# A change to a kernel

A Trainium2 kernel in Tile for eight cores. Each change is traced through the code before it is run; then its result is given, and at the end why.

## The inputs

From the reference program:

~~~python
kernel_name = 'mk_seq_preln_d1_jaxref_r8_6cd500'
~~~

The reference program's inputs, by name, type and shape, before any split over the cores:

~~~text
L0_attn_x: bfloat16 [4, 512, 256]
L0_attn_Wq: bfloat16 [256, 256]
L0_attn_Wk: bfloat16 [256, 256]
L0_attn_Wv: bfloat16 [256, 256]
L0_attn_Wo: bfloat16 [256, 256]
L0_attn_lq1: bfloat16 [8]
L0_attn_lk1: bfloat16 [8]
L0_attn_lq2: bfloat16 [8]
L0_attn_lk2: bfloat16 [8]
L0_ffn_router_weight: bfloat16 [16, 256]
L0_ffn_e_bias: bfloat16 [16]
L0_ffn_w_up: bfloat16 [16, 256, 128]
L0_ffn_w_down: bfloat16 [16, 128, 256]
L0_ffn_shared_up: bfloat16 [256, 512]
L0_ffn_shared_down: bfloat16 [512, 256]
~~~

## The kernel

This version passes the check below.

~~~python
import math
import ml_dtypes
import numpy as np
import concourse.bass as bass
import concourse.tile as tile
from concourse import mybir
from concourse.libnrt import PhysicalAddress, get_dma_mask_from_physical, logical_to_physical_core_id
BF = mybir.dt.bfloat16
F32 = mybir.dt.float32
I16 = mybir.dt.int16
ALU = mybir.AluOpType
AF = mybir.ActivationFunctionType
AX = mybir.AxisListType
LAMBDA_INIT = 0.8 - 0.6 * math.exp(-0.3 * 12)
EPS = 1e-5
N_WARM = 8
PE_, ACT_, DVE_ = mybir.EngineType.PE, mybir.EngineType.Activation, mybir.EngineType.DVE
def route(k, node, logical):
    first = logical - logical % 8
    phys = [logical_to_physical_core_id(first + r, node, trn_type="TRN2") for r in range(8)]
    masks = []
    for p in phys:
        free = get_dma_mask_from_physical(p, phys[0])
        masks.append(sum(1 << e for e in range(16) if free >> e & 1))
    rank = logical % 8
    assert phys[rank] == k % 128
    return rank, PhysicalAddress.from_phys(phys[0]), masks[rank], sum(m.bit_count() for m in masks)
def input_shard_spec():
    return {"L0_attn_x": (("core_a", "core_b"), None, None)}
def _mask_table():
    k = np.arange(128)[:, None]
    i = np.arange(64)[None, :]
    big = np.float32(3.3895e38)
    return np.stack([np.where(k <= 2 * i + h, big, np.float32(0)) for h in range(2)]).astype(np.float32)
def _slow_mask_table():
    i = np.arange(128)[:, None]
    k = np.arange(512)[None, :] - 256
    return np.stack([np.where(k <= 2 * i + h, 0.0, -3e38) for h in range(2)]).astype(np.float32)
SAFE_SCORE = 60.0
SAFE_ROW = (SAFE_SCORE / (8 ** -0.5 * 256 * 1.02)) ** 2 / 8
def kernel(tc, ins, outs):
    nc = tc.nc
    out = outs[0]
    x = ins["L0_attn_x"]
    pid = nc.partition_id()
    h = pid % 2
    mask_dram = nc.inline_tensor(_mask_table(), name="mask_tab")
    hv = np.zeros((128, 8), np.float32)
    for p in range(128):
        hv[p, (p % 32) // 8] = 8 ** -0.5
        hv[p, 4 + p // 32] = 1.0
    blk = np.kron(np.eye(16, dtype=np.float32), np.ones((8, 8), np.float32))
    blk_dram = nc.inline_tensor(blk, name="blk_tab")
    slow_mask_dram = nc.inline_tensor(_slow_mask_table().astype(ml_dtypes.bfloat16), name="slow_mask_tab")
    hv_dram = nc.inline_tensor(hv, name="hv_tab")
    tie_dram = nc.inline_tensor((-np.arange(16) * 2.0 ** -22).astype(ml_dtypes.bfloat16)[None], name="tie_tab")
    from contextlib import ExitStack
    with ExitStack() as es:
        cst = es.enter_context(tc.sbuf_pool(name="cst", bufs=1))
        wk = es.enter_context(tc.sbuf_pool(name="wk", bufs=2))
        pp = es.enter_context(tc.sbuf_pool(name="pp", bufs=8))
        psc = es.enter_context(tc.psum_pool(name="psc", bufs=2))
        ppo = es.enter_context(tc.psum_pool(name="ppo", bufs=2))
        pms = es.enter_context(tc.psum_pool(name="pms", bufs=2))
        nc.scalar.preload_act_table_set("natural_log_exp_and_others")
        zt = cst.tile([128, 512], BF, name="zt")
        nc.vector.memset(zt[:], 0.0)
        pz_ = psc.tile([128, 512], F32, name="sc")
        for i in range(N_WARM):
            nc.tensor.matmul(pz_[:], lhsT=zt[:, 0:128], rhs=zt[:], start=True, stop=True)
        xt = cst.tile([128, 4, 256], BF, name="xt")
        xv = x[0].rearrange("(t p) d -> p t d", p=128)
        nc.sync.dma_start(out=xt[:, 0:2], in_=xv[:, 0:2])
        nc.scalar.dma_start(out=xt[:, 2:4], in_=xv[:, 2:4])
        def load_w(name, eng, rows, cols):
            t = cst.tile([128, rows // 128, cols], BF, name=name)
            eng.dma_start(out=t[:], in_=ins[name].rearrange("(k p) c -> p k c", p=128))
            return t
        wq = load_w("L0_attn_Wq", nc.sync, 256, 256)
        wkk = load_w("L0_attn_Wk", nc.scalar, 256, 256)
        hvt = cst.tile([128, 8], F32, name="hvt")
        nc.sync.dma_start(out=hvt[:], in_=hv_dram[:])
        blkt = cst.tile([128, 128], F32, name="blkt")
        nc.scalar.dma_start(out=blkt[:], in_=blk_dram[:])
        wv = load_w("L0_attn_Wv", nc.sync, 256, 256)
        lv = cst.tile([128, 4, 8], BF, name="lv")
        for i, n in enumerate(("L0_attn_lq1", "L0_attn_lk1", "L0_attn_lq2", "L0_attn_lk2")):
            nc.sync.dma_start(out=lv[:, i], in_=ins[n][:].partition_broadcast(128))
        rw = cst.tile([16, 256], BF, name="rw")
        nc.sync.dma_start(out=rw[:], in_=ins["L0_ffn_router_weight"][:, :])
        bias = cst.tile([1, 2, 16], BF, name="bias")
        nc.sync.dma_start(out=bias[:, 0], in_=ins["L0_ffn_e_bias"][:].unsqueeze(0))
        nc.sync.dma_start(out=bias[:, 1], in_=tie_dram[:])
        cm = cst.tile([128, 512], BF, name="cm")
        nc.sync.dma_start(out=cm[:], in_=slow_mask_dram[bass.ds(h, 1)].rearrange("o q k -> (o q) k"))
        ident = cst.tile([128, 128], BF, name="ident")
        nc.gpsimd.memset(ident[:], 1.0)
        nc.gpsimd.affine_select(
            out=ident[:], in_=ident[:], pattern=[[-1, 128]], compare_op=ALU.is_equal,
            fill=0.0, base=0, channel_multiplier=1,
        )
        ones1 = cst.tile([128, 1], BF, name="ones1")
        nc.vector.memset(ones1[:], 1.0)
        epst = cst.tile([128, 1], F32, name="epst")
        nc.vector.memset(epst[:], EPS)
        lnli = cst.tile([128, 1], F32, name="lnli")
        nc.vector.memset(lnli[:], math.log(1.0 - LAMBDA_INIT))
        mask = cst.tile([128, 64], BF, name="mask")
        nc.gpsimd.dma_start(out=mask[:], in_=mask_dram[bass.ds(h, 1)].rearrange("o k i -> (o k) i"))
        VA = cst.tile([128, 4, 16, 17], BF, name="VA")
        nc.gpsimd.memset(VA[:, :, :, 16:17], 1.0)
        PZ = []
        for i in range(2):
            pz = cst.tile([128, 16, 128], BF, name=f"PZ{i}")
            nc.gpsimd.memset(pz[:, :, 0:64], 0.0)
            PZ.append(pz)
        wup = cst.tile([128, 2, 20, 128], BF, name="wup")
        wupv = ins["L0_ffn_w_up"].rearrange("e (k p) i -> p k e i", p=128)
        wo = load_w("L0_attn_Wo", nc.sync, 256, 256)
        for k in range(2):
            nc.sync.dma_start(out=wup[:, k, 0:16], in_=wupv[:, k])
        nc.sync.dma_start(
            out=wup[:, :, 16:20].rearrange("p k e i -> p k (e i)"),
            in_=ins["L0_ffn_shared_up"].rearrange("(k p) i -> p k i", p=128),
        )
        wdn = cst.tile([128, 20, 256], BF, name="wdn")
        nc.sync.dma_start(out=wdn[:, 0:16], in_=ins["L0_ffn_w_down"].rearrange("e i d -> i e d"))
        nc.sync.dma_start(
            out=wdn[:, 16:20], in_=ins["L0_ffn_shared_down"].rearrange("(e i) d -> i e d", i=128)
        )
        xq = cst.tile([128, 2, 256], BF, name="xq")
        xqv = x[0].rearrange("(u p hh) d -> u p hh d", u=2, hh=2)
        for u in range(2):
            nc.gpsimd.dma_start(out=xq[:, u], in_=xqv[u][:, bass.ds(h, 1)].rearrange("p o d -> p (o d)"))
        every = cst.tile([128, 2, 8, 256], BF, name="every")
        def init_every():
            nc.sync.dma_start(
                out=every[:].rearrange("p u (a b) d -> p (u a) (b d)", b=2),
                in_=S0.x2T[:].rearrange("p s k q -> p (s k q)").unsqueeze(1).to_broadcast([128, 8, 512]),
            )
        xT = cst.tile([128, 2, 512], BF, name="xT")
        KT = cst.tile([128, 2, 512], BF, name="KT")
        KM = cst.tile([128, 2, 4, 512], BF, name="KM")
        nc.gpsimd.memset(KM[:, :, :, 256:512], 0.0)
        QM = cst.tile([128, 2, 4, 256], BF, name="QM")
        mv1 = cst.tile([128, 4, 2], F32, name="mv1")
        ln1 = cst.tile([128, 4], F32, name="ln1")
        rs1 = cst.tile([128, 4], F32, name="rs1")
        st1 = cst.tile([128, 4, 6], F32, name="st1")
        def p_stats(t):
            nc.vector.bn_stats(out=st1[:, t], in_=xt[:, t])
        def p_rstd(u):
            for t in (2 * u, 2 * u + 1):
                nc.vector.bn_aggr(out=mv1[:, t], in_=st1[:, t])
            s = slice(2 * u, 2 * u + 2)
            nc.scalar.activation(out=ln1[:, s], in_=mv1[:, s, 1], func=AF.Ln, bias=epst[:])
            nc.scalar.activation(out=rs1[:, s], in_=ln1[:, s], func=AF.Exp, scale=-0.5)
        def p_xhat(u):
            xh = wk.tile([128, 2, 256], BF, name="xh")
            for t in range(2):
                tt = 2 * u + t
                nc.vector.tensor_scalar(
                    out=xh[:, t], in0=xt[:, tt], scalar1=mv1[:, tt, 0:1], scalar2=rs1[:, tt : tt + 1],
                    op0=ALU.subtract, op1=ALU.mult,
                )
            return xh
        def p_T(xh, pt):
            for t in range(2):
                for k in range(2):
                    nc.tensor.transpose(
                        pt[:, k, 128 * t : 128 * t + 128], xh[:, t, 128 * k : 128 * k + 128], ident[:]
                    )
        xTd = xT[:].rearrange("p k (i hh) -> p k i hh", hh=2)
        def p_k(u, c, pk):
            for k in range(2):
                nc.tensor.matmul(
                    pk, lhsT=wkk[:, k, 128 * c : 128 * c + 128], rhs=xT[:, k, 256 * u : 256 * u + 256],
                    start=(k == 0), stop=(k == 1),
                )
        def p_q(u, c, pq):
            for k in range(2):
                nc.tensor.matmul(
                    pq, lhsT=wq[:, k, 128 * c : 128 * c + 128],
                    rhs=xTd[:, k, 128 * u : 128 * u + 128, bass.ds(h, 1)],
                    start=(k == 0), stop=(k == 1),
                )
        def p_q_masked(u, c, pq):
            nc.vector.tensor_tensor(
                out=QM[:, c, :, 128 * u : 128 * u + 128], in0=pq.unsqueeze(1).to_broadcast([128, 4, 128]),
                in1=hvt[:, 0:4].unsqueeze(2).to_broadcast([128, 4, 128]), op=ALU.mult,
            )
        def p_v(u, eng):
            pv = pms.tile([128, 2, 256], F32, name="ms")
            for t in range(2):
                for k in range(2):
                    nc.tensor.matmul(
                        pv[:, t], lhsT=xT[:, k, 256 * u + 128 * t : 256 * u + 128 * t + 128],
                        rhs=wv[:, k], start=(k == 0), stop=(k == 1),
                    )
            eng(out=VA[:, 2 * u : 2 * u + 2, :, 0:16], in_=pv[:].rearrange("p t (v e) -> p t v e", e=16))
        gq_ = []
        grow = cst.tile([128, 2], F32, name="grow")
        def unsafe_scores():
            pg = psc.tile([128, 2, 2, 128], F32, name="sc")
            for i, w in enumerate((wq, wkk)):
                for c in range(2):
                    for k in range(2):
                        cs = slice(128 * c, 128 * c + 128)
                        nc.tensor.matmul(
                            pg[:, i, c], lhsT=w[:, k, cs], rhs=w[:, k, cs], start=(k == 0), stop=(k == 1)
                        )
            gq = cst.tile([128, 2, 128], F32, name="gq")
            nc.vector.tensor_tensor(
                out=gq[:], in0=pg[:, 0], in1=blkt[:].unsqueeze(1).to_broadcast([128, 2, 128]), op=ALU.mult
            )
            gk = cst.tile([128, 2, 128], F32, name="gk")
            nc.scalar.copy(out=gk[:], in_=pg[:, 1])
            nc.gpsimd.tensor_tensor(out=gq[:], in0=gq[:], in1=gk[:], op=ALU.mult)
            gq_.append(gq)
        flag = cst.tile([1, 1], mybir.dt.int32, name="flag")
        over = cst.tile([128, 2], BF, name="over")
        def flag_rows():
            nc.vector.tensor_reduce(out=grow[:], in_=gq_[0][:], axis=AX.X, op=ALU.add)
            nc.vector.tensor_scalar(out=over[:], in0=grow[:], scalar1=SAFE_ROW, scalar2=None, op0=ALU.is_gt)
        def set_flag():
            pf = pms.tile([1, 2], F32, name="ms")
            nc.tensor.matmul(pf[:], lhsT=ones1[:], rhs=over[:], start=True, stop=True)
            with nc.allow_low_precision("a count of at most 256, exact in int32"):
                nc.vector.tensor_reduce(out=flag[:], in_=pf[:], axis=AX.X, op=ALU.add)
        with tc.manual_schedule(engines={PE_, ACT_, DVE_}):
            p_stats(0)
            p_stats(1)
            p_rstd(0)
            p_stats(2)
            p_stats(3)
            xh0 = p_xhat(0)
            pt0 = pms.tile([128, 2, 256], BF, name="ms")
            p_T(xh0, pt0)
            p_rstd(1)
            nc.vector.tensor_copy(out=xT[:, :, 0:256], in_=pt0[:])
            unsafe_scores()
            pk0 = pms.tile([128, 256], F32, name="ms")
            pq0 = ppo.tile([128, 128], F32, name="po")
            p_k(0, 0, pk0[:])
            p_q(0, 0, pq0[:])
            for r in range(4):
                nc.scalar.activation(
                    out=KM[:, 0, r, 0:256], in_=pk0[:], func=AF.Copy, scale=hvt[:, 4 + r : 5 + r],
                )
            p_q_masked(0, 0, pq0[:])
            xh1 = p_xhat(1)
            pk1 = pms.tile([128, 256], F32, name="ms")
            pq1 = ppo.tile([128, 128], F32, name="po")
            p_k(0, 1, pk1[:])
            p_q(0, 1, pq1[:])
            p_q_masked(0, 1, pq1[:])
            flag_rows()
            nc.vector.tensor_copy(out=KT[:, 1, 0:256], in_=pk1[:])
            for r in range(4):
                nc.vector.tensor_scalar(
                    out=KM[:, 1, r, 0:256], in0=KT[:, 1, 0:256], scalar1=hvt[:, 4 + r : 5 + r], scalar2=None,
                    op0=ALU.mult,
                )
        def prep1():
            pt1 = ppo.tile([128, 2, 256], BF, name="po")
            p_T(xh1, pt1)
            nc.vector.tensor_copy(out=xT[:, :, 256:512], in_=pt1[:])
            p_v(0, nc.vector.tensor_copy)
            yield
            pq = ppo.tile([128, 2, 128], F32, name="po")
            pk = pms.tile([128, 2, 256], F32, name="ms")
            for c in range(2):
                p_q(1, c, pq[:, c])
            for c in range(2):
                p_k(1, c, pk[:, c])
            nc.vector.tensor_copy(out=KT[:, :, 256:512], in_=pk[:])
            p_q_masked(1, 0, pq[:, 0])
            for r in range(4):
                rs_ = slice(32 * r, 32 * r + 32)
                nc.gpsimd.tensor_copy(out=KM[rs_, :, r, 256:512], in_=KT[rs_, :, 256:512])
            p_q_masked(1, 1, pq[:, 1])
            yield
            p_v(1, nc.vector.tensor_copy)
        att_s = cst.tile([128, 2, 16, 16], F32, name="att_s")
        ss_s = cst.tile([128, 2, 16], F32, name="ss_s")
        def guarded_attention():
            sl = cst.tile([128, 2, 32, 16], F32, name="sl")
            KMg = KM[:].rearrange("p c r k -> p (c r) k")
            with tc.For_i(0, 8, 1) as g:
                for u in range(2):
                    nk = 256 * (u + 1)
                    for v in range(4):
                        ps = pms.tile([128, 512], F32, name="ms")
                        nc.tensor.matmul(
                            ps[:, 0:nk],
                            lhsT=QM[:, bass.ds(g // 4, 1), v, 128 * u : 128 * u + 128].rearrange("p o q -> p (o q)"),
                            rhs=KMg[:, bass.ds(g, 1), 0:nk].rearrange("p o k -> p (o k)"), start=True, stop=True,
                        )
                        sm = wk.tile([128, 512], F32, name="sm")
                        nc.vector.tensor_tensor(
                            out=sm[:, 0:nk], in0=ps[:, 0:nk], in1=cm[:, 512 - nk : 512], op=ALU.add
                        )
                        nm = wk.tile([128, 1], F32, name="nm")
                        nc.vector.tensor_reduce(out=nm[:], in_=sm[:, 0:nk], axis=AX.X, op=ALU.max)
                        nc.vector.tensor_scalar(out=nm[:], in0=nm[:], scalar1=-1.0, scalar2=None, op0=ALU.mult)
                        pe = wk.tile([128, 512], BF, name="pe")
                        nc.scalar.activation(out=pe[:, 0:nk], in_=sm[:, 0:nk], func=AF.Exp, bias=nm[:])
                        ptr = pms.tile([128, 4, 128], BF, name="ms")
                        for kb in range(nk // 128):
                            nc.tensor.transpose(ptr[:, kb], pe[:, 128 * kb : 128 * kb + 128], ident[:])
                        pT = wk.tile([128, 4, 128], BF, name="pT")
                        nc.vector.tensor_copy(out=pT[:, 0 : nk // 128], in_=ptr[:, 0 : nk // 128])
                        pos = pms.tile([128, 17], F32, name="ms")
                        for kb in range(nk // 128):
                            nc.tensor.matmul(
                                pos[:], lhsT=pT[:, kb],
                                rhs=VA[:, kb, bass.ds(2 * g + v // 2, 1)].rearrange("p o e -> p (o e)"),
                                start=(kb == 0), stop=(kb == nk // 128 - 1),
                            )
                        rc = wk.tile([128, 1], F32, name="rc")
                        nc.vector.reciprocal(out=rc[:], in_=pos[:, 16:17])
                        nc.vector.tensor_scalar(
                            out=sl[:, u, bass.ds(4 * g + v, 1)].rearrange("p o e -> p (o e)"), in0=pos[:, 0:16],
                            scalar1=rc[:, 0:1], scalar2=None, op0=ALU.mult,
                        )
            for u in range(2):
                sv = sl[:, u].rearrange("p (a s) e -> p a s e", s=2)
                nc.vector.scalar_tensor_tensor(
                    out=att_s[:, u], in0=sv[:, :, 1], scalar=nlam[:, 0:1], in1=sv[:, :, 0], op0=ALU.mult, op1=ALU.add,
                )
                ssq = wk.tile([128, 16, 16], F32, name="ssq")
                nc.vector.tensor_tensor(out=ssq[:], in0=att_s[:, u], in1=att_s[:, u], op=ALU.mult)
                nc.vector.tensor_reduce(out=ss_s[:, u], in_=ssq[:], axis=AX.X, op=ALU.add)
        def take_guarded(u):
            with tc.If(unsafe_dve > 0, preferred_fallthrough_block=False):
                nc.vector.tensor_copy(
                    out=att[:, u].rearrange("p a e -> p (a e)"), in_=att_s[:, u].rearrange("p a e -> p (a e)")
                )
                nc.vector.tensor_copy(out=rms_ss[:, u], in_=ss_s[:, u])
        nlam = cst.tile([128, 1], F32, name="nlam")
        wrT = cst.tile([128, 2, 16], BF, name="wrT")
        biast = cst.tile([128, 16], F32, name="biast")
        tie = cst.tile([128, 16], F32, name="tie")
        ones_row = cst.tile([1, 128], BF, name="ones_row")
        nc.vector.memset(ones_row[:], 1.0)
        def lam_const():
            lp = cst.tile([128, 2, 8], F32, name="lp")
            lvv = lv[:].rearrange("p (a b) e -> p a b e", b=2)
            nc.gpsimd.tensor_tensor(out=lp[:], in0=lvv[:, :, 0], in1=lvv[:, :, 1], op=ALU.mult)
            ls = cst.tile([128, 2], F32, name="ls")
            nc.vector.tensor_reduce(out=ls[:], in_=lp[:], axis=AX.X, op=ALU.add)
            le = cst.tile([128, 2], F32, name="le")
            nc.scalar.activation(out=le[:], in_=ls[:], func=AF.Exp)
            nc.vector.scalar_tensor_tensor(
                out=nlam[:], in0=le[:, 1:2], scalar=-LAMBDA_INIT, in1=le[:, 0:1],
                op0=ALU.add, op1=ALU.subtract,
            )
        def router_consts():
            pr = pms.tile([128, 2, 16], BF, name="ms")
            for k in range(2):
                nc.tensor.transpose(pr[:, k], rw[:, 128 * k : 128 * k + 128], ident[0:16, 0:16])
            nc.vector.tensor_scalar(out=wrT[:], in0=pr[:], scalar1=-1.0, scalar2=None, op0=ALU.mult)
            pb = pms.tile([128, 2, 16], F32, name="ms")
            for i in range(2):
                nc.tensor.matmul(pb[:, i], lhsT=ones_row[:], rhs=bias[:, i], start=True, stop=True)
            nc.vector.tensor_copy(out=tie[:], in_=pb[:, 1])
            nc.vector.tensor_tensor(out=biast[:], in0=pb[:, 0], in1=tie[:], op=ALU.add)
        rms_ss = cst.tile([128, 2, 16], F32, name="rms_ss")
        att = cst.tile([128, 2, 16, 16], F32, name="att")
        y = cst.tile([128, 2, 256], BF, name="y")
        def apply_mask(ap, n, pool):
            m = mask[:].unsqueeze(1).to_broadcast([128, n, 64])
            if not pool:
                nc.vector.tensor_tensor(out=ap, in0=ap, in1=m, op=ALU.min)
            else:
                i = ap.bitcast(I16)
                nc.gpsimd.tensor_tensor(out=i, in0=i, in1=m.bitcast(I16), op=ALU.min)
        class Half:
            def __init__(self, u, c, order, norms):
                self.u, self.c, self.po = u, c, None
                self.units = [Unit(self, kb, rp) for kb, rp in order]
                self.left = [sum(1 for t in self.units if t.rp in (None, rp)) for rp in range(2)]
                self.norms = norms
            def norm(self, rp, n):
                u, c, po = self.u, self.c, self.po
                hs = slice(8 * rp, 8 * rp + n)
                rec = wk.tile([128, n], F32, name="rec")
                nc.vector.reciprocal(out=rec[:], in_=po[:, hs, 16])
                on = wk.tile([128, n, 16], F32, name="on")
                nc.vector.tensor_tensor(
                    out=on[:], in0=po[:, hs, 0:16],
                    in1=rec[:].unsqueeze(2).to_broadcast([128, n, 16]), op=ALU.mult,
                )
                onv = on[:].rearrange("p (a s) e -> p a s e", s=2)
                vs = slice(8 * c + 4 * rp, 8 * c + 4 * rp + n // 2)
                av = att[:, u, vs]
                nc.vector.scalar_tensor_tensor(
                    out=av, in0=onv[:, :, 1], scalar=nlam[:, 0:1], in1=onv[:, :, 0],
                    op0=ALU.mult, op1=ALU.add,
                )
                sq = wk.tile([128, n // 2, 16], F32, name="sq")
                nc.vector.tensor_tensor(out=sq[:], in0=av, in1=av, op=ALU.mult)
                nc.vector.tensor_reduce(out=rms_ss[:, u, vs], in_=sq[:], axis=AX.X, op=ALU.add)
        class Unit:
            def __init__(self, half, kb, rp):
                self.half, self.kb, self.rp = half, kb, rp
                self.masked = kb >= 2 * half.u
                self.delay = 2
                if self.masked:
                    self.delay = (3 if half.u == 0 else 5) if rp is None else 4 if half.u == 1 else 2
            def scores(self):
                u, c, kb = self.half.u, self.half.c, self.kb
                ks = slice(128 * kb, 128 * kb + 128)
                if self.rp is None:
                    ps = psc.tile([128, 4, 4, 64], F32, name="sc")
                    for r in range(4):
                        nc.tensor.matmul(
                            ps[:, r], lhsT=KM[:, c, r, ks], rhs=QM[:, c, :, 128 * u + 64 : 128 * u + 128],
                            start=True, stop=True,
                        )
                    self.P = PZ[c]
                    P = self.P[:, :, 64:128]
                    nc.scalar.activation(out=P, in_=ps[:].rearrange("p r v q -> p (r v) q"), func=AF.Exp)
                    apply_mask(P, 16, u == 1 or c == 0)
                else:
                    ps = psc.tile([128, 2, 512], F32, name="sc")
                    for rr in range(2):
                        nc.tensor.matmul(
                            ps[:, rr], lhsT=KM[:, c, 2 * self.rp + rr, ks],
                            rhs=QM[:, c, :, 128 * u : 128 * u + 128], start=True, stop=True,
                        )
                    self.P = pp.tile([128, 8, 128], BF, name="P")
                    nc.scalar.activation(
                        out=self.P[:].rearrange("p a q -> p (a q)"),
                        in_=ps[:].rearrange("p a n -> p (a n)"), func=AF.Exp,
                    )
                    if self.masked:
                        apply_mask(self.P[:, :, 0:64], 8, u == 1)
            def pv(self):
                H = self.half
                first = H.po is None
                if first:
                    H.po = ppo.tile([128, 16, 17], F32, name="po")
                rps = (0, 1) if self.rp is None else (self.rp,)
                for rp in rps:
                    for j in range(8):
                        hd = 8 * rp + j
                        nc.tensor.matmul(
                            H.po[:, hd], lhsT=self.P[:, hd if self.rp is None else j],
                            rhs=VA[:, self.kb, 8 * H.c + hd // 2],
                            start=first, stop=True, skip_group_check=True,
                        )
                        first = False
                    H.left[rp] -= 1
                if H.u == H.c == 1:
                    for rp in range(2):
                        if H.left[rp] == 0 and rp not in H.norms:
                            H.norms.append(rp)
                            H.norm(rp, 8)
                elif H.left == [0, 0]:
                    H.norm(0, 16)
        def att_scale(u):
            lnr = wk.tile([128, 16], F32, name="lnr")
            nc.scalar.activation(out=lnr[:], in_=rms_ss[:, u], func=AF.Ln, scale=1.0 / 16, bias=epst[:])
            rr_ = wk.tile([128, 16], F32, name="rr_")
            nc.scalar.activation(out=rr_[:], in_=lnr[:], func=AF.Exp, scale=-0.5, bias=lnli[:])
            an = wk.tile([128, 16, 16], BF, name="an")
            nc.vector.tensor_tensor(
                out=an[:], in0=att[:, u], in1=rr_[:].unsqueeze(2).to_broadcast([128, 16, 16]), op=ALU.mult
            )
            return an
        class St:
            pass
        def post_a(S, u):
            S.u = u
            S.tail = u == 1
            pool, tag = pms, "ms"
            take_guarded(u)
            an = att_scale(u)
            anf = an[:].rearrange("p v e -> p (v e)")
            yield
            pa = pool.tile([128, 2, 128], BF, name=tag)
            for k in range(2):
                nc.tensor.transpose(pa[:, k], anf[:, 128 * k : 128 * k + 128], ident[:])
            aT = wk.tile([128, 2, 128], BF, name="aT")
            nc.vector.tensor_copy(out=aT[:], in_=pa[:])
            yield
            pw = pool.tile([128, 256], F32, name=tag)
            for k in range(2):
                nc.tensor.matmul(pw[:], lhsT=aT[:, k], rhs=wo[:, k], start=(k == 0), stop=(k == 1))
            x1 = S.x1 = wk.tile([128, 256], F32, name="x1")
            nc.vector.tensor_tensor(out=x1[:], in0=pw[:], in1=xq[:, u], op=ALU.add)
            st = wk.tile([128, 6], F32, name="st")
            mv = wk.tile([128, 2], F32, name="mv")
            nc.vector.bn_stats(out=st[:], in_=x1[:])
            nc.vector.bn_aggr(out=mv[:], in_=st[:])
            xh = wk.tile([128, 2, 256], BF, name="x2hl")
            nc.vector.tensor_scalar(out=xh[:, 0], in0=x1[:], scalar1=mv[:, 0:1], scalar2=None, op0=ALU.subtract)
            nc.vector.scalar_tensor_tensor(
                out=xh[:, 1], in0=x1[:], scalar=mv[:, 0:1], in1=xh[:, 0], op0=ALU.subtract, op1=ALU.subtract,
            )
            ln = wk.tile([128, 1], F32, name="ln")
            nc.scalar.activation(out=ln[:], in_=mv[:, 1:2], func=AF.Ln, bias=epst[:])
            rs = wk.tile([128, 1], F32, name="rs")
            nc.scalar.activation(out=rs[:], in_=ln[:], func=AF.Exp, scale=-0.5)
            rs2 = S.rs2 = wk.tile([128, 1], F32, name="rs2")
            nc.scalar.activation(out=rs2[:], in_=ln[:], func=AF.Exp, scale=-1.0)
            x2T = S.x2T = wk.tile([128, 2, 2, 128], BF, name="x2T")
            yield
            px = pool.tile([128, 2, 2, 128], BF, name=tag)
            for s in range(2):
                if s == 1:
                    yield
                for k in range(2):
                    nc.tensor.transpose(px[:, s, k], xh[:, s, 128 * k : 128 * k + 128], ident[:])
                if S.tail and s == 0:
                    nc.scalar.copy(out=x2T[:, s], in_=px[:, s])
                else:
                    nc.vector.tensor_copy(out=x2T[:, s], in_=px[:, s])
            yield
            plg = pool.tile([128, 16], F32, name=tag)
            for i, (s, k) in enumerate(((0, 0), (0, 1), (1, 0), (1, 1))):
                nc.tensor.matmul(plg[:], lhsT=x2T[:, s, k], rhs=wrT[:, k], start=(i == 0), stop=(i == 3))
            ex = wk.tile([128, 16], F32, name="ex")
            nc.scalar.activation(out=ex[:], in_=plg[:], func=AF.Exp, scale=rs[:, 0:1])
            scr = wk.tile([128, 16], F32, name="scr")
            nc.vector.tensor_scalar(out=ex[:], in0=ex[:], scalar1=1.0, scalar2=None, op0=ALU.add)
            nc.vector.reciprocal(out=scr[:], in_=ex[:])
            s8 = wk.tile([128, 4, 2, 4], F32, name="s8")
            nc.vector.tensor_tensor(
                out=s8[:], in0=scr[:].rearrange("p (g o e) -> p g o e", g=4, o=1).to_broadcast([128, 4, 2, 4]),
                in1=biast[:].rearrange("p (g o e) -> p g o e", g=4, o=1).to_broadcast([128, 4, 2, 4]), op=ALU.add,
            )
            s8f = s8[:].rearrange("p g o e -> p g (o e)")
            prs = wk.tile([128, 4, 2, 4], F32, name="prs")
            for d in range(2):
                nc.vector.tensor_tensor(
                    out=prs[:, :, d], in0=s8f[:, :, 0:4], in1=s8f[:, :, 1 + d : 5 + d], op=ALU.add
                )
            gs = wk.tile([128, 8], F32, name="gs")
            nc.gpsimd.memset(gs[:, 4:8], -1e30)
            nc.vector.tensor_reduce(
                out=gs[:, 0:4], in_=prs[:].rearrange("p g d e -> p g (d e)"), axis=AX.X, op=ALU.max
            )
            g8 = wk.tile([128, 8], F32, name="g8")
            nc.vector.max(out=g8[:], in_=gs[:])
            ms_ = wk.tile([128, 4, 4], F32, name="ms_")
            nc.vector.scalar_tensor_tensor(
                out=ms_[:], in0=gs[:, 0:4].unsqueeze(2).to_broadcast([128, 4, 4]), scalar=g8[:, 1:2],
                in1=s8f[:, :, 0:4], op0=ALU.is_ge, op1=ALU.mult,
            )
            msf = ms_[:].rearrange("p a b -> p (a b)")
            nc.vector.tensor_tensor(out=msf, in0=msf, in1=tie[:], op=ALU.add)
            m8 = wk.tile([128, 8], F32, name="m8")
            nc.vector.max(out=m8[:], in_=msf)
            cb = S.cb = wk.tile([128, 16], BF, name="cb")
            den = wk.tile([128, 1], F32, name="den")
            nc.vector.scalar_tensor_tensor(
                out=cb[:], in0=msf, scalar=m8[:, 1:2], in1=scr[:], op0=ALU.is_ge, op1=ALU.mult,
                accum_out=den[:],
            )
            w = S.w = wk.tile([128, 1], F32, name="w")
            nc.vector.tensor_scalar(out=den[:], in0=den[:], scalar1=1e-20, scalar2=None, op0=ALU.add)
            nc.vector.reciprocal(out=den[:], in_=den[:])
            nc.vector.tensor_tensor(out=w[:], in0=den[:], in1=rs2[:], op=ALU.mult)
            S.done = True
        def post_up(S):
            tail = S.tail
            pd = S.pd = ppo.tile([128, 2, 256], F32, name="po")
            n_g = 8 if tail else 4
            S.acts = []
            for e0, n in [(16, 4)] + [(e0, n_g) for e0 in range(0, 16, n_g)]:
                yield
                ph = psc.tile([128, n, 128], F32, name="sc")
                for e in range(n):
                    for k in range(2):
                        nc.tensor.matmul(
                            ph[:, e], lhsT=wup[:, k, e0 + e], rhs=S.x2T[:, 0, k],
                            start=(k == 0), stop=(k == 1),
                        )
                r = wk.tile([128, n, 128], BF, name="r", bufs=6)
                q = wk.tile([128, n, 128], BF, name="q", bufs=6)
                nc.scalar.activation(out=r[:], in_=ph[:], func=AF.Relu)
                if tail and e0 != 16:
                    nc.scalar.activation(out=q[:], in_=r[:], func=AF.Square)
                else:
                    (nc.vector if tail else nc.gpsimd).tensor_tensor(out=q[:], in0=r[:], in1=r[:], op=ALU.mult)
                if e0 == 16:
                    for e in range(4):
                        nc.tensor.matmul(
                            pd[:, 1], lhsT=q[:, e], rhs=wdn[:, 16 + e], start=(e == 0), stop=(e == 3),
                            skip_group_check=True,
                        )
                    x1s = S.x1s = wk.tile([128, 256], F32, name="x1s")
                    nc.vector.scalar_tensor_tensor(
                        out=x1s[:], in0=pd[:, 1], scalar=S.rs2[:, 0:1], in1=S.x1[:], op0=ALU.mult, op1=ALU.add,
                    )
                else:
                    S.acts += [(e1, q[:, e1 - e0 : e1 - e0 + 4]) for e1 in range(e0, e0 + n_g, 4)]
        def post_down(S):
            for e1, q in S.acts:
                pool, tag = (pms, "ms") if S.tail else (psc, "sc")
                pc = pool.tile([128, 4, 128], F32, name=tag)
                for e in range(4):
                    nc.tensor.matmul(
                        pc[:, e], lhsT=S.cb[:, e1 + e : e1 + e + 1].to_broadcast([128, 128]), rhs=ident[:],
                        start=True, stop=True,
                    )
                a = wk.tile([128, 4, 128], BF, name="a")
                if not S.tail or e1 >= 4:
                    cbt = wk.tile([128, 4, 128], BF, name="cbt")
                    nc.scalar.copy(out=cbt[:], in_=pc[:])
                    nc.vector.tensor_tensor(out=a[:], in0=q, in1=cbt[:], op=ALU.mult)
                else:
                    nc.vector.tensor_tensor(out=a[:], in0=q, in1=pc[:], op=ALU.mult)
                for e in range(4):
                    nc.tensor.matmul(
                        S.pd[:, 0], lhsT=a[:, e], rhs=wdn[:, e1 + e], start=False,
                        stop=(e1 + e == 15), skip_group_check=True,
                    )
            nc.vector.scalar_tensor_tensor(
                out=y[:, S.u], in0=S.pd[:, 0], scalar=S.w[:, 0:1], in1=S.x1s[:], op0=ALU.mult, op1=ALU.add,
            )
        F = lambda kb: [(kb, 0), (kb, 1)]
        halves = [
            Half(0, 0, F(0) + [(1, None)], []),
            Half(0, 1, [(1, None)] + F(0), []),
            Half(1, 0, F(1) + [(3, None)] + F(2) + F(0), []),
            Half(1, 1, [(3, None)] + F(2) + F(1) + F(0), []),
        ]
        units = [t for H in halves for t in H.units]
        S0, S1 = St(), St()
        p1, a0, u0 = prep1(), post_a(S0, 0), post_up(S0)
        unsafe_dve = None
        def guard():
            nonlocal unsafe_dve
            unsafe = nc.values_load(flag[0:1, 0:1], min_val=0, max_val=256)
            unsafe_dve = nc.values_load(flag[0:1, 0:1], engines=[DVE_], min_val=0, max_val=256)
            with tc.If(unsafe > 0, preferred_fallthrough_block=False):
                guarded_attention()
        steps = {
            0: [p1], 1: [p1], 2: [lam_const], 3: [p1], 4: [set_flag], 5: [guard], 7: [a0], 9: [router_consts], 12: [a0], 13: [a0], 16: [a0], 17: [a0], 18: [a0, init_every],
        }
        done = set()
        def emit_pv(i):
            for H in halves:
                for t in H.units:
                    j = units.index(t)
                    if j not in done and j + t.delay <= i:
                        done.add(j)
                        t.pv()
                if any(units.index(t) not in done for t in H.units):
                    break
        with tc.manual_schedule(engines={PE_}):
            for i, t in enumerate(units):
                t.scores()
                emit_pv(i)
                for f in steps.get(i, []):
                    if callable(f):
                        f()
                    else:
                        next(f, None)
            emit_pv(1000)
        for f in (p1, a0):
            for _ in f:
                pass
        for _ in post_a(S1, 1):
            pass
        for _ in u0:
            pass
        post_down(S0)
        for _ in post_up(S1):
            pass
        post_down(S1)
        ov = out.rearrange("b (u p hh) d -> u p b (hh d)", u=2, hh=2)
        with tc.collective(replica_groups=[list(range(8))], shared_outs=[every[:]], sems=2) as cc:
            for u in range(2):
                for arm in tc.SwitchCoreId([mybir.EngineType.Pool], n=256):
                    rank, root, mask_, total = route(int(arm), arm.node_id_4, arm.logical)
                    cc.remote_dma(
                        every[:, u, rank], y[:, u], remote_sem=cc.sems[u], pid=root.pnc,
                        routing_id=root.rid, dma_engine_mask=mask_,
                    )
                    if rank == 0:
                        cc.wait_inc(cc.sems[u], total, acquire=[every[:, u]])
            for u in range(2):
                (nc.sync, nc.scalar)[u].dma_start(
                    out=ov[u], in_=every[:, u].rearrange("p (b hh) d -> p b (hh d)", hh=2)
                )
~~~

## The check

Each version is built for the chip and then run in the instruction-level simulator with its race detector on. The run must end, and the outputs must be finite and agree with the reference within bounds. A version can fail by a data race, a semaphore race, a deadlock, NaN or inf, wrong values, a read of memory that it has not written, or a refusal by the build. The simulator fills memory that was never written with NaN and refuses most reads of bytes that still belong to an earlier tile. Tile gives a tile its slot at its first write; tiles of one tag take their slots in the order in which the code first writes them, while other ready work may be reordered; a deadlock over slots is found when the kernel is built. The race detector takes semaphore waits and drains, with what follows from them, as order. Queue order serves between TensorE's matmuls and transposes, except in the row-tile case below; on another engine it does not order a compute instruction's write after an earlier compute instruction's read, whatever the distance. It also counts as data races, when nothing orders them, two engines on one PSUM bank and 32-partition quadrant, reads included; two matmuls from different row tiles of one tiling mode into one bank and quadrant; and two Pool instructions in which different Q7 cores both read or both write the same 16 partitions, the cores being counted from each operand's start partition. A wait on an engine's compute instruction covers its earlier compute instructions. Most reads of SBUF or PSUM bytes last written under another tensor's name are refused, padding included.

## Change 1, to the kernel above

~~~diff
--- before.py
+++ after.py
@@ -31,13 +31,16 @@
     k = np.arange(128)[:, None]
     i = np.arange(64)[None, :]
     big = np.float32(3.3895e38)
-    return np.stack([np.where(k <= 2 * i + h, big, np.float32(0)) for h in range(2)]).astype(np.float32)
+    keep = [k <= 2 * i + h for h in range(2)]
+    tab = [np.stack([np.where(m, big, 0), np.where(m, 0, -3e38)], axis=1) for m in keep]
+    return np.stack(tab).astype(ml_dtypes.bfloat16)
 def _slow_mask_table():
     i = np.arange(128)[:, None]
     k = np.arange(512)[None, :] - 256
     return np.stack([np.where(k <= 2 * i + h, 0.0, -3e38) for h in range(2)]).astype(np.float32)
 SAFE_SCORE = 60.0
 SAFE_ROW = (SAFE_SCORE / (8 ** -0.5 * 256 * 1.02)) ** 2 / 8
+SAFE_BITS = int(np.float32(SAFE_ROW).view(np.int32))
 def kernel(tc, ins, outs):
     nc = tc.nc
     out = outs[0]
@@ -105,8 +108,9 @@
         nc.vector.memset(epst[:], EPS)
         lnli = cst.tile([128, 1], F32, name="lnli")
         nc.vector.memset(lnli[:], math.log(1.0 - LAMBDA_INIT))
-        mask = cst.tile([128, 64], BF, name="mask")
-        nc.gpsimd.dma_start(out=mask[:], in_=mask_dram[bass.ds(h, 1)].rearrange("o k i -> (o k) i"))
+        masks = cst.tile([128, 2, 64], BF, name="masks")
+        nc.gpsimd.dma_start(out=masks[:], in_=mask_dram[bass.ds(h, 1)].rearrange("o k s i -> (o k) s i"))
+        mask = masks[:, 0]
         VA = cst.tile([128, 4, 16, 17], BF, name="VA")
         nc.gpsimd.memset(VA[:, :, :, 16:17], 1.0)
         PZ = []
@@ -141,6 +145,7 @@
         xT = cst.tile([128, 2, 512], BF, name="xT")
         KT = cst.tile([128, 2, 512], BF, name="KT")
         KM = cst.tile([128, 2, 4, 512], BF, name="KM")
+        nc.gpsimd.memset(KM[:, 1, :, 0:256], 0.0)
         nc.gpsimd.memset(KM[:, :, :, 256:512], 0.0)
         QM = cst.tile([128, 2, 4, 256], BF, name="QM")
         mv1 = cst.tile([128, 4, 2], F32, name="mv1")
@@ -198,9 +203,10 @@
                         rhs=wv[:, k], start=(k == 0), stop=(k == 1),
                     )
             eng(out=VA[:, 2 * u : 2 * u + 2, :, 0:16], in_=pv[:].rearrange("p t (v e) -> p t v e", e=16))
-        gq_ = []
-        grow = cst.tile([128, 2], F32, name="grow")
-        def unsafe_scores():
+        gram = cst.tile([128, 2, 2, 128], F32, name="gram")
+        gprod = cst.tile([128, 2, 128], BF, name="gprod")
+        flag = cst.tile([1, 1], F32, name="flag")
+        def grams():
             pg = psc.tile([128, 2, 2, 128], F32, name="sc")
             for i, w in enumerate((wq, wkk)):
                 for c in range(2):
@@ -209,24 +215,16 @@
                         nc.tensor.matmul(
                             pg[:, i, c], lhsT=w[:, k, cs], rhs=w[:, k, cs], start=(k == 0), stop=(k == 1)
                         )
-            gq = cst.tile([128, 2, 128], F32, name="gq")
-            nc.vector.tensor_tensor(
-                out=gq[:], in0=pg[:, 0], in1=blkt[:].unsqueeze(1).to_broadcast([128, 2, 128]), op=ALU.mult
-            )
-            gk = cst.tile([128, 2, 128], F32, name="gk")
-            nc.scalar.copy(out=gk[:], in_=pg[:, 1])
-            nc.gpsimd.tensor_tensor(out=gq[:], in0=gq[:], in1=gk[:], op=ALU.mult)
-            gq_.append(gq)
-        flag = cst.tile([1, 1], mybir.dt.int32, name="flag")
-        over = cst.tile([128, 2], BF, name="over")
-        def flag_rows():
-            nc.vector.tensor_reduce(out=grow[:], in_=gq_[0][:], axis=AX.X, op=ALU.add)
-            nc.vector.tensor_scalar(out=over[:], in0=grow[:], scalar1=SAFE_ROW, scalar2=None, op0=ALU.is_gt)
+            nc.scalar.copy(out=gram[:], in_=pg[:])
+        def gram_products():
+            nc.gpsimd.tensor_tensor(out=gram[:, 0], in0=gram[:, 0], in1=gram[:, 1], op=ALU.mult)
+            nc.gpsimd.tensor_tensor(
+                out=gprod[:], in0=gram[:, 0], in1=blkt[:].unsqueeze(1).to_broadcast([128, 2, 128]), op=ALU.mult
+            )
         def set_flag():
-            pf = pms.tile([1, 2], F32, name="ms")
-            nc.tensor.matmul(pf[:], lhsT=ones1[:], rhs=over[:], start=True, stop=True)
-            with nc.allow_low_precision("a count of at most 256, exact in int32"):
-                nc.vector.tensor_reduce(out=flag[:], in_=pf[:], axis=AX.X, op=ALU.add)
+            pf = pms.tile([1, 256], F32, name="ms")
+            nc.tensor.matmul(pf[:], lhsT=ones1[:], rhs=gprod[:].rearrange("p c q -> p (c q)"), start=True, stop=True)
+            nc.vector.tensor_reduce(out=flag[:], in_=pf[:], axis=AX.X, op=ALU.max)
         with tc.manual_schedule(engines={PE_, ACT_, DVE_}):
             p_stats(0)
             p_stats(1)
@@ -238,7 +236,7 @@
             p_T(xh0, pt0)
             p_rstd(1)
             nc.vector.tensor_copy(out=xT[:, :, 0:256], in_=pt0[:])
-            unsafe_scores()
+            grams()
             pk0 = pms.tile([128, 256], F32, name="ms")
             pq0 = ppo.tile([128, 128], F32, name="po")
             p_k(0, 0, pk0[:])
@@ -248,26 +246,24 @@
                     out=KM[:, 0, r, 0:256], in_=pk0[:], func=AF.Copy, scale=hvt[:, 4 + r : 5 + r],
                 )
             p_q_masked(0, 0, pq0[:])
-            xh1 = p_xhat(1)
             pk1 = pms.tile([128, 256], F32, name="ms")
             pq1 = ppo.tile([128, 128], F32, name="po")
             p_k(0, 1, pk1[:])
             p_q(0, 1, pq1[:])
-            p_q_masked(0, 1, pq1[:])
-            flag_rows()
             nc.vector.tensor_copy(out=KT[:, 1, 0:256], in_=pk1[:])
             for r in range(4):
-                nc.vector.tensor_scalar(
-                    out=KM[:, 1, r, 0:256], in0=KT[:, 1, 0:256], scalar1=hvt[:, 4 + r : 5 + r], scalar2=None,
-                    op0=ALU.mult,
-                )
+                rs_ = slice(32 * r, 32 * r + 32)
+                nc.gpsimd.tensor_copy(out=KM[rs_, 1, r, 0:256], in_=KT[rs_, 1, 0:256])
+            p_q_masked(0, 1, pq1[:])
+            xh1 = p_xhat(1)
         def prep1():
-            pt1 = ppo.tile([128, 2, 256], BF, name="po")
+            p_v(0, nc.vector.tensor_copy)
+            yield
+            pt1 = pms.tile([128, 2, 256], BF, name="ms")
             p_T(xh1, pt1)
             nc.vector.tensor_copy(out=xT[:, :, 256:512], in_=pt1[:])
-            p_v(0, nc.vector.tensor_copy)
             yield
-            pq = ppo.tile([128, 2, 128], F32, name="po")
+            pq = pms.tile([128, 2, 128], F32, name="ms")
             pk = pms.tile([128, 2, 256], F32, name="ms")
             for c in range(2):
                 p_q(1, c, pq[:, c])
@@ -332,7 +328,7 @@
                 nc.vector.tensor_tensor(out=ssq[:], in0=att_s[:, u], in1=att_s[:, u], op=ALU.mult)
                 nc.vector.tensor_reduce(out=ss_s[:, u], in_=ssq[:], axis=AX.X, op=ALU.add)
         def take_guarded(u):
-            with tc.If(unsafe_dve > 0, preferred_fallthrough_block=False):
+            with tc.If(unsafe_dve > SAFE_BITS, preferred_fallthrough_block=False):
                 nc.vector.tensor_copy(
                     out=att[:, u].rearrange("p a e -> p (a e)"), in_=att_s[:, u].rearrange("p a e -> p (a e)")
                 )
@@ -369,7 +365,7 @@
         att = cst.tile([128, 2, 16, 16], F32, name="att")
         y = cst.tile([128, 2, 256], BF, name="y")
         def apply_mask(ap, n, pool):
-            m = mask[:].unsqueeze(1).to_broadcast([128, n, 64])
+            m = mask.unsqueeze(1).to_broadcast([128, n, 64])
             if not pool:
                 nc.vector.tensor_tensor(out=ap, in0=ap, in1=m, op=ALU.min)
             else:
@@ -405,9 +401,10 @@
             def __init__(self, half, kb, rp):
                 self.half, self.kb, self.rp = half, kb, rp
                 self.masked = kb >= 2 * half.u
+                self.pe_mask = self.masked and half.u == 0 and rp is not None
                 self.delay = 2
                 if self.masked:
-                    self.delay = (3 if half.u == 0 else 5) if rp is None else 4 if half.u == 1 else 2
+                    self.delay = (3 if half.u == 0 else 5) if rp is None else 4 if half.u == 1 else 3
             def scores(self):
                 u, c, kb = self.half.u, self.half.c, self.kb
                 ks = slice(128 * kb, 128 * kb + 128)
@@ -429,12 +426,19 @@
                             ps[:, rr], lhsT=KM[:, c, 2 * self.rp + rr, ks],
                             rhs=QM[:, c, :, 128 * u : 128 * u + 128], start=True, stop=True,
                         )
+                    if self.pe_mask:
+                        for rr in range(2):
+                            nc.tensor.matmul(
+                                ps[:, rr].rearrange("p (v q) -> p v q", v=4)[:, :, 0:64], lhsT=ident[:],
+                                rhs=masks[:, 1].unsqueeze(1).to_broadcast([128, 4, 64]), start=False, stop=True,
+                                skip_group_check=True,
+                            )
                     self.P = pp.tile([128, 8, 128], BF, name="P")
                     nc.scalar.activation(
                         out=self.P[:].rearrange("p a q -> p (a q)"),
                         in_=ps[:].rearrange("p a n -> p (a n)"), func=AF.Exp,
                     )
-                    if self.masked:
+                    if self.masked and not self.pe_mask:
                         apply_mask(self.P[:, :, 0:64], 8, u == 1)
             def pv(self):
                 H = self.half
@@ -634,12 +638,14 @@
         unsafe_dve = None
         def guard():
             nonlocal unsafe_dve
-            unsafe = nc.values_load(flag[0:1, 0:1], min_val=0, max_val=256)
-            unsafe_dve = nc.values_load(flag[0:1, 0:1], engines=[DVE_], min_val=0, max_val=256)
-            with tc.If(unsafe > 0, preferred_fallthrough_block=False):
+            bits = flag[:].bitcast(mybir.dt.int32)
+            top = int(np.float32(3e38).view(np.int32))
+            unsafe = nc.values_load(bits, min_val=-top, max_val=2 ** 31 - 1)
+            unsafe_dve = nc.values_load(bits, engines=[DVE_], min_val=-top, max_val=2 ** 31 - 1)
+            with tc.If(unsafe > SAFE_BITS, preferred_fallthrough_block=False):
                 guarded_attention()
         steps = {
-            0: [p1], 1: [p1], 2: [lam_const], 3: [p1], 4: [set_flag], 5: [guard], 7: [a0], 9: [router_consts], 12: [a0], 13: [a0], 16: [a0], 17: [a0], 18: [a0, init_every],
+            1: [p1, p1], 2: [p1, lam_const], 4: [gram_products], 6: [p1, set_flag], 8: [guard], 9: [a0], 10: [router_consts], 12: [a0], 13: [a0], 16: [a0], 17: [a0], 18: [a0, init_every],
         }
         done = set()
         def emit_pv(i):
~~~

### Trace

1. Inventory, in diff order.
- `_mask_table`: two planes per parity (min table, additive table), bf16, shape (2,128,2,64).
- `SAFE_BITS`: int32 bits of the threshold.
- `masks` [128,2,64] replaces `mask`; `mask = masks[:, 0]`.
- Pool memset of `KM[:, 1, :, 0:256]`.
- `gram`, `gprod`, F32 `flag` replace `gq`, `gk`, `grow`, `over`; `pg` is read by ScalarE only; `pf` is [1,256].
- First block: `KM[:,1,r,0:256]` filled by Pool copies; `xh1` moved last.
- `prep1`: re-split; `pt1` and `pq` move from tag "po" to "ms".
- `pe_mask`: an additive matmul into `ps`; delay 2 becomes 3.
- `guard`: bitcast load, compare with `SAFE_BITS`; `steps` renumbered.

2. Mask table. Each `np.stack([...], axis=1)` gives (128,2,64); the outer stack gives (2,128,2,64). `mask_dram[bass.ds(h, 1)]` with `"o k s i -> (o k) s i"` is [128,2,64], matching `masks`. 3.3895e38 rounds to the largest bf16 and -3e38 stays finite. The DMA no longer casts. `apply_mask` takes `mask.unsqueeze(1)` on an AP of [128,64], the same shape as before. Closed.

3. Does the additive matmul accumulate or overwrite? `ps` is [128,2,512] F32, so each `ps[:, rr]` is one 2 KiB bank. The score matmul writes all 512 columns with `start=True`, setting their bits. The mask matmul has `start=False`; its output is columns 128v..128v+63 of that bank, 256 columns. The Trainium skill's PSUM page says a matmul without `first_mm` adds where the bit is set. rr=1 starts in another bank, so its clear does not touch rr=0. Both writers are full-array TensorE instructions in order. Closed.

4. Are the added values right? `lhsT=ident` gives row k of `masks[:,1]`: one term times 1 and 127 terms times 0, all finite. Masked scores become about -3e38, and Exp yields 0 without inf. The rhs step-0 dimension has shape [128,4,64], equal to the output view. Kept pairs get 0. Only kb=0, u=0 units set `pe_mask`, where `k <= 2*i + h` for i below 64 is exactly causality; queries 64..127 see all of keys 0..127. Values agree.

5. KM for c=1. `hv[p, 4 + p // 32] = 1`, so the old scaled copy left rows 32r..32r+31 of `KM[:, 1, r, 0:256]` nonzero and the other rows zero. The memset writes zeros to all of `KM[:, 1, :, 0:256]`, then four copies fill those row blocks from `KT[rs_, 1, 0:256]`, written by DVE first. Columns 0:256 of c=0 are still fully written by ScalarE. No unwritten byte remains.

6. Can the memset and the shifted-partition copies race between Q7 cores? Copy r=1 starts at partition 32, so its core 0 writes bytes that the memset's core 2 wrote. This is a write after write on one tensor, and Tile records WAW dependencies and generates the semaphores. The four copies themselves take disjoint partitions, for KT reads as well as KM writes. The printed lines show no unordered pair; this remains the riskiest access.

7. Gram path. `pg` is 2·2·128·4 = 2048 bytes, one bank, evacuated by one ScalarE copy. Pool then multiplies SBUF operands only, in place, and multiplies by `blkt` into bf16 `gprod`, all on 128 partitions from 0, so each core keeps its own rows. The old flag summed rows; the new matmul with `ones1` sums columns. Both Gram matrices and `blk` are symmetric, so the sums agree up to bf16 rounding of about 0.4 %. `pf` is 1 KiB in one bank, and DVE reduces it with max.

8. Is an integer compare valid on float bits? `SAFE_ROW` = (60/92.32)²/8, about 0.053, positive. Positive floats order as their int32 bits, and negative ones are negative integers. The total over columns is a sum of squares of head-block products, so the max is nonnegative and lies inside `min_val=-top`, `max_val=2**31-1`. Both constants fit 32 bits. How the builder treats a negative minimum is not printed.

9. First-block order. PE: `p_T(xh0)`, grams, pk0, pq0, pk1, pq1. "ms" slots: pt0 in 0, pk0 in 1, pk1 in 0 after the xT copy. "po": pq0, pq1. DVE: xT copy, QM c=0, KT, QM c=1, then `p_xhat(1)`, with no later dependence on itself. ScalarE: gram copy, then four KM copies. No cycle.

10. `prep1` slots. Step 1: `pv` and `pt1` take the "ms" slots of pk0 and pk1, freed once pk0 is read and by the KT copy. Step 2: `pq` needs `pv` copied to VA, `pk` needs the xT copy; both are DVE work already traced. Step 6: `pv` and `pf` take the slots of `pq` and `pk`, freed by both QM reads and the KT copy. `pf` waits for `gprod`, traced at step 4, which depends on nothing later. In "po", H0 and H1 now follow pq0 and pq1 directly. No slot wait closes on itself.

11. Delays by hand. Half 0: units 0,1,2 at i=3,4,5. Half 1: units 3,4,5 at 6,7,8. The last u=0 norm is thus emitted in `emit_pv(8)`; `take_guarded(0)` comes with `a0` at step 9, after `guard` at 8 sets `unsafe_dve`. VA blocks 0,1 arrive at step 1, before pv at 3; VA blocks 2,3 at step 6, before pv at 13. QM u=1 arrives at step 2, before unit 6. `lam_const` at 2 precedes the first norm at 5.

12. P and PZ reuse. The ninth P is unit 11's, and unit 0 was consumed at 3. Unit 18 reuses unit 9's, consumed at 13. PZ0: unit 2 consumed at 5, rewritten at 8. PZ1: unit 3 at 6, rewritten at 13. `router_consts` at 10 precedes logits at 17. Closed.

13. Leftovers. `gq_`, `grow`, `over` and `flag_rows` have no remaining reader. The guarded path reads KM, QM and VA, all complete by step 8.

14. Weighing: no certain fault was found. The riskiest new accesses are the Pool copies over the Pool memset, closed by Tile's WAW tracking on KM, and the `start=False` mask add, closed by the full-bank `start=True` write before it. The residual doubt is the negative `min_val` and Pool core ordering. The forecast is a pass.

Verdict before the run: it passes the check (chance of passing: 77 in 100).

### Result

The version passed the check.

## Why change 1 passed

A near version read memory that it had not written, or went out of bounds:

~~~text
concourse.bass_interp.WorkerFailure: Worker process crashed during simulation: 1 (exit code 1), 2 (exit code 1), 3 (exit code 1), 4 (exit code 1), 5 (exit code 1), 6 (exit code 1), 7 (exit code 1), 8 (exit code 1)
Worker 1 raised RuntimeError: Attempt to read data for sbuf tensor nlam_251 (id: 45) accessed memory that's uninitialized
(The other workers' errors are in this exception's `raised`, and on stderr.)
~~~

From that version to this one (the hunks that bear on the fault; 12 others are left out):

~~~diff
--- before.py
+++ after.py
@@ -409,7 +402,8 @@
                 self.half, self.kb, self.rp = half, kb, rp
                 self.masked = kb >= 2 * half.u
+                self.pe_mask = self.masked and half.u == 0 and rp is not None
                 self.delay = 2
                 if self.masked:
-                    self.delay = (3 if half.u == 0 else 5) if rp is None else 4 if half.u == 1 else 2
+                    self.delay = (3 if half.u == 0 else 5) if rp is None else 4 if half.u == 1 else 3
             def scores(self):
                 u, c, kb = self.half.u, self.half.c, self.kb
@@ -638,10 +639,12 @@
         def guard():
             nonlocal unsafe_dve
-            unsafe = nc.values_load(flag[0:1, 0:1], min_val=0, max_val=256)
-            unsafe_dve = nc.values_load(flag[0:1, 0:1], engines=[DVE_], min_val=0, max_val=256)
-            with tc.If(unsafe > 0, preferred_fallthrough_block=False):
+            bits = flag[:].bitcast(mybir.dt.int32)
+            top = int(np.float32(3e38).view(np.int32))
+            unsafe = nc.values_load(bits, min_val=-top, max_val=2 ** 31 - 1)
+            unsafe_dve = nc.values_load(bits, engines=[DVE_], min_val=-top, max_val=2 ** 31 - 1)
+            with tc.If(unsafe > SAFE_BITS, preferred_fallthrough_block=False):
                 guarded_attention()
         steps = {
-            1: [p1], 2: [p1], 3: [p1], 4: [p1, unsafe_scores], 5: [lam_const], 6: [flag_rows, set_flag], 8: [guard], 9: [a0], 10: [router_consts], 12: [a0], 13: [a0], 16: [a0], 17: [a0], 18: [a0, init_every],
+            1: [p1, p1], 2: [p1, lam_const], 4: [gram_products], 6: [p1, set_flag], 8: [guard], 9: [a0], 10: [router_consts], 12: [a0], 13: [a0], 16: [a0], 17: [a0], 18: [a0, init_every],
         }
         done = set()
~~~

The place that the near version broke is the write of `nlam`. `Half.norm` reads it through `scalar=nlam[:, 0:1]`, and only `lam_const` writes it. Each trip of the unit loop runs `t.scores()`, then `emit_pv(i)`, then the entries of `steps`. Half 0 ends with unit 2, `(1, None)`, whose delay is 3, so its `pv` and `H.norm(0, 16)` are emitted in `emit_pv(5)`. This version has `2: [p1, lam_const]`, so the write is emitted three trips earlier and Tile has a read-after-write to wait on.

The near version has `5: [lam_const]`. There unit 2's delay is also 3, because only the final value of the `self.delay` line moves from 2 to 3. `emit_pv(5)` therefore emits the norm before the entries of step 5 run. The read stands ahead of the only write, and Tile can order it only as a read before a later write. The message names `nlam_251` and says "accessed memory that's uninitialized". It does not print the reading instruction; by emission order it is the `scalar_tensor_tensor` in half 0's norm, since half 1's norm and the read in `guarded_attention` are emitted after trip 5. The rule comes from the code's emission order and the message.

On a chip. No chip run of this version is shown, and a pass in the simulator leaves that open.

The trace in hindsight. The forecast was right. Step 11 decided it: "`lam_const` at 2 precedes the first norm at 5" recounts correctly, since unit 2 plus delay 3 gives 5. Step 12 has one false number, "logits at 17". The matmul into `plg` stands after the fifth `yield` of `post_a`, so the sixth `a0` entry emits it, at trip 18. `router_consts` at 10 still precedes it, so the step's conclusion holds.

Step 7's "agree up to bf16 rounding of about 0.4 %" holds for each product; for a column sum with mixed signs it is a guess. Step 14 ranked the Pool copies and the mask add as riskiest and did not name the `nlam` order that the near version broke.

The result settles the negative `min_val` for the build, and step 6's Pool order only for the simulator.

To carry over. When a change re-times helpers in a step table, compute for each constant the trip at which its first reader is emitted, and check whether that trip's consumers are emitted before or after the table's entries.
